# A change to a kernel

A Trainium2 kernel in raw Bass. Each change is traced through the code before it is run; then its result is given, and at the end why.

## The inputs

The reference program's inputs, by name, type and shape:

~~~text
x: float32 [2, 1024, 256]
ctx_1024: float32 [2, 64, 256]
mask_BxS2_if1: int32 [2, 64]
mask_BxS2_ik1: int32 [2, 64]
L0_attn_Wq: float32 [256, 256]
L0_attn_Wk: float32 [256, 64]
L0_attn_Wv: float32 [256, 64]
L0_attn_Wo: float32 [256, 256]
L0_xattn_Wq: float32 [256, 256]
L0_xattn_bq: float32 [256]
L0_xattn_Wk: float32 [256, 256]
L0_xattn_bk: float32 [256]
L0_xattn_Wv: float32 [256, 256]
L0_xattn_bv: float32 [256]
L0_xattn_Wo: float32 [256, 256]
L0_xattn_bo: float32 [256]
L0_ffn_gate_w: float32 [256, 8]
L0_ffn_bias: float32 [8]
L0_ffn_up_w: float32 [8, 256, 1024]
L0_ffn_up_b: float32 [8, 1024]
L0_ffn_down_w: float32 [8, 1024, 256]
L0_ffn_down_b: float32 [8, 256]
L0_ffn_sw_up: float32 [256, 1024]
L0_ffn_sb_up: float32 [1024]
L0_ffn_sw_down: float32 [1024, 256]
L0_ffn_sb_down: float32 [256]
L1_attn_time_mix_k: float32 [256]
L1_attn_time_mix_v: float32 [256]
L1_attn_time_mix_r: float32 [256]
L1_attn_time_decay: float32 [256]
L1_attn_time_first: float32 [256]
L1_attn_Wk: float32 [256, 256]
L1_attn_Wv: float32 [256, 256]
L1_attn_Wr: float32 [256, 256]
L1_attn_Wo: float32 [256, 256]
L1_attn_ln_w: float32 [256]
L1_attn_ln_b: float32 [256]
L1_xattn_Wq_w: float32 [256, 256]
L1_xattn_Wq_b: float32 [256]
L1_xattn_Wk_w: float32 [256, 256]
L1_xattn_Wk_b: float32 [256]
L1_ffn_w_gate: float32 [16, 256]
L1_ffn_w1_e: float32 [16, 128, 256]
L1_ffn_w3_e: float32 [16, 128, 256]
L1_ffn_w2_e: float32 [16, 256, 128]
L1_ffn_w1_s: float32 [256, 256]
L1_ffn_w3_s: float32 [256, 256]
L1_ffn_w2_s: float32 [256, 256]
~~~

## The kernel

This version passes the check below. Parts that the changes do not touch are left out, as marked.

~~~python
from contextlib import ExitStack
import numpy as np
import concourse.bass as bass
from concourse import mybir
F32 = mybir.dt.float32
BF16 = mybir.dt.bfloat16
I32 = mybir.dt.int32
ALU = mybir.AluOpType
ACT = mybir.ActivationFunctionType
AX_X = mybir.AxisListType.X
ds = bass.ds
P = 128
B, S, D = 2, 1024, 256
# ... lines 14 to 29 left out
    def sb(self, name, shape, dt=F32):
        return self.stack.enter_context(self.nc.sbuf_tensor(f"{self.name}_{name}", shape, dt))
    def ps(self, name, shape, dt=F32):
        return self.stack.enter_context(self.nc.psum_tensor(f"{self.name}_{name}", shape, dt))
    def sem(self, name):
        s = self.stack.enter_context(self.nc.semaphore(f"{self.name}_{name}"))
        self.sems.append(s.num)
        return s
# ... lines 38 to 57 left out
    def __init__(self, eng, sem, passed=None):
        self.eng, self.sem, self.n, self.base, self.passed = eng, sem, 0, 0, passed
# ... lines 60 to 63 left out
    def wait(self, n=None):
# ... lines 65 to 71 left out
        self.before, self.per = self.n, per
# ... lines 73 to 129 left out
        self.plan, self.base, self.at, self.count = plan, base, [], [0] * len(base)
# ... lines 131 to 139 left out
        for (what, k), (bank, n) in zip(self.plan, self.at):
            yield what, k, bank, (self.base[bank] + n if bank is not None else None)
    def value(self, step):
        bank, n = self.at[self.plan.index(step)]
        return bank, self.base[bank] + n
    def after(self, times=1):
        return [b + times * c for b, c in zip(self.base, self.count)]
def looped(plan, i, banks, uses, before=None):
# ... lines 148 to 156 left out
def attention_stage(nc, a, G, y_sb, X):
    sc = Scope(nc, "att")
    sb, ps, sem = sc.sb, sc.ps, sc.sem
# ... lines 160 to 176 left out
    XCUT = (0, S // 2, S, T)
    qkv_ready, v_read = pj.sem("qkv_ready"), pj.sem("v_read")
    parts_ready, rope_done, v_blank = pj.sem("parts_ready"), pj.sem("rope_done"), pj.sem("v_blank")
    with nc.Block() as block:
        @block.sync
        def _(sp):
            def load_x(n):
                part = slice(XCUT[n], XCUT[n + 1])
                sp.dma_start(xTb[:, :, part], a["xT"][:, :, part]).then_inc(x_in[n], 16)
# ... lines 186 to 193 left out
        def _(pool):
# ... lines 195 to 204 left out
            with pool.Fori(0, B) as b:
                for t in range(TB):
                    pool.wait_ge(parts_ready, TB * b + t + 1)
                    by_group = [m[:, t % 2, 0:NH, :].rearrange("p (g r) d -> p g (r d)", g=KVH) for m in (tcos, tsin)]
                    pool.tensor_tensor(q_sb[:, ds(KVH * b, KVH), t, :], by_group[0], by_group[1], ALU.add)
                    last = pool.tensor_tensor(k_sb[:, ds(KVH * b, KVH), t, :], tcos[:, t % 2, NH:NH + KVH, :],
# ... lines 211 to 213 left out
        def _(act):
            act.sem_inc(v_read, 2)
            act.wait_ge(v_blank, 2)
            with act.Fori(0, B) as b:
                for t in range(TB):
                    act.wait_ge(parts_ready, TB * b + t + 1)
                    act.activation(v_sb[:, ds(KVH * b, KVH), t, 0:HD],
                                   PQ[:, t % 2, 320:384].rearrange("p (g d) -> p g d", d=HD),
                                   ACT.Copy).then_inc(v_read, 1)
# ... lines 223 to 275 left out
    def build(eng, ch, i, p, ready, copies=True):
        q = q_sb[:, ds(i, 1), :, :].rearrange("p o t (r d) -> p (o t) r d", d=HD)
        k = k_sb[:, ds(i, 1), :, :].rearrange("p o t d -> p (o t) d")
# ... lines 279 to 302 left out
    with nc.Block() as block:
# ... lines 304 to 308 left out
        def _(pool):
            ch = Chain(pool, pool_chain, G.passed)
            BUILD = 8
            def copy_v(i, p):
                pool.tensor_copy(vst[p][:, :, :], v_sb[:, ds(i, 1), :, :].rearrange("p o t d -> p (o t) d")
# ... lines 314 to 346 left out
        def _(act):
# ... lines 348 to 352 left out
            act.activation(ks(2), ks(0), ACT.Copy)
            act.activation(ks(5), ks(0), ACT.Copy)
            act.activation(qs(1), qs(0), ACT.Copy)
            act.activation(qs(4), qs(0), ACT.Copy)
            act.wait_ge(dve_chain, 6)
            act.activation(ks(3), ks(1), ACT.Copy)
            act.activation(qs(3), qs(2), ACT.Copy).then_inc(stack0_ready, 1)
            def step(i, p, placed):
                for what, k, bank, value in placed.steps():
                    if what == "trm":
                        act.wait_ge(bank_ready[bank], value)
                        act.activation(qT[1 - p][MROW:P, k, :], RBb[bank][MROW:P, :],
                                       ACT.Copy).then_inc(bank_free[bank], 1)
                    if what == "trK":
                        act.wait_ge(bank_ready[bank], value)
                        act.activation(kT[buf_of(p, k)][:, :], RBb[bank], ACT.Copy).then_inc(bank_free[bank], 1)
                    if what == "trQ":
                        act.wait_ge(bank_ready[bank], value)
                        act.activation(qT[buf_of(p, k)][0:MROW, k % REP, :], RBb[bank][0:MROW, :],
                                       ACT.Copy).then_inc(bank_free[bank], 1)
# ... lines 373 to 380 left out
                    if what == "oc":
# ... lines 382 to 384 left out
                        act.activation(oT[k][:, :], OT[:, :], ACT.Copy).then_inc(ot_copied, 1)
# ... lines 386 to 392 left out
        def _(dve):
# ... lines 394 to 398 left out
            def step(i, p, placed):
                for what, k, bank, value in placed.steps():
# ... lines 401 to 418 left out
                    if what == "otr":
# ... lines 420 to 422 left out
                        y = y_sb[:, ds(i, 1), 4 * k:4 * k + 4, :].rearrange("p o t (r d) -> p (o t) r d", d=HD)
# ... lines 424 to 512 left out
class Cross0:
    SK = 64
# ... lines 515 to 518 left out
        sb = self.sc.sb
# ... lines 520 to 542 left out
        for to, name in ((self.wo, "Wo"), (self.wx_f, "WX"), (self.cT_f[:, :, :], "ctxT"), (self.mcol_i[:, :], "mask0c")):
# ... lines 544 to 549 left out
    def constants(self, pool):
# ... lines 551 to 563 left out
        for u in range(2):
            part = self.ones2[self.SK * u:self.SK * u + self.SK, :, :, :]
            ch.link(pool.affine_select(out=part, in_=part, compare_op=ALU.not_equal, fill=1.0, base=-u,
# ... lines 567 to 581 left out
        for u in range(2):
            part = slice(self.SK * u, self.SK * u + self.SK)
            ch.link(pool.tensor_copy(self.causal[part, :], self.cuts[part, u, :]))
# ... lines 585 to 616 left out
        self.at, self.count, turn = {}, [0] * 8, {ring: 0 for ring in self.RINGS}
# ... lines 618 to 628 left out
def xattn_stage(nc, a, G, y_sb, X):
    sc = Scope(nc, "xa")
    sb, ps, sem = sc.sb, sc.ps, sc.sem
    J, SK, HH, NG, NP = XJ, X.SK, X.HH, XGROUPS, XPAIRS
    W, NPT = J * P, 8
# ... lines 634 to 671 left out
    at = Banks(PLAN)
# ... lines 673 to 684 left out
        bank, n = at[step]
        eng.wait_ge(ready[bank], n)
    def drained(eng, step):
        bank, n = at[step]
        eng.wait_ge(free[bank], n)
    def acquire(eng, step):
        bank, n = at[step]
# ... lines 692 to 697 left out
    with nc.Block() as block:
# ... lines 699 to 740 left out
        def _(act):
            act.wait_ge(X.loaded, 16 * X.LOADS)
            act.activation(cT[:, :, :], X.cT_f[:, :, :], ACT.Copy)
            act.activation(wx[:, 1, :, :], X.wx_f[:, 1, :, :], ACT.Copy).then_inc(cast_a, 1)
            for what, g, k in PLAN:
# ... lines 746 to 748 left out
                if what == "k":
# ... lines 750 to 752 left out
                    act.activation(k0[:, k, :], R[:, bank, 0:B * SK], ACT.Copy).then_inc(free[bank], 1)
                    drained(act, step)
                    act.activation(k1[:, k, :], k0[:, k, :], ACT.Identity, bias=bcol[:, 1, k:k + 1]).then_inc(k_set, 1)
                    if k == 1:
                        act.activation(wx[:, 0, :, :], X.wx_f[:, 0, :, :], ACT.Copy)
                        act.activation(wx[:, 3, :, :], X.wx_f[:, 3, :, :], ACT.Copy).then_inc(cast_a, 1)
                if what == "v":
                    filled(act, step)
                    act.activation(v0[:, k, :], R[:, bank, 0:D], ACT.Copy).then_inc(free[bank], 1)
                if what == "ty":
# ... lines 763 to 765 left out
                    act.activation(yT[:, k, :], R[:, bank, :], ACT.Copy).then_inc(free[bank], 1)
# ... lines 767 to 774 left out
                if what == "tx":
# ... lines 776 to 778 left out
                    act.activation(xbT[p][:, :, :], Rb[bank].rearrange("p (k c) -> p k c", k=KD),
                                   ACT.Copy).then_inc(free[bank], 1)
                if what == "q":
                    filled(act, step)
                    act.activation(q0[:, k, :], R[:, bank, :], ACT.Copy).then_inc(free[bank], 1)
# ... lines 784 to 788 left out
                if what == "mT":
# ... lines 790 to 792 left out
                    act.activation(mT[p][:, :], Rb[bank][0:96, 0:W], ACT.Copy).then_inc(free[bank], 1)
# ... lines 794 to 799 left out
                if what == "nm":
# ... lines 801 to 803 left out
                    act.activation(num[:, k, :], R[:, NUM[k], :], ACT.Copy).then_inc(num_read, 1)
                if what == "ox":
# ... lines 806 to 808 left out
                    act.activation(o0[:, 2 * k:2 * k + 2, :], R[:, bank, :].rearrange("p (j c) -> p j c", j=2),
                                   ACT.Copy).then_inc(free[bank], 1)
# ... lines 811 to 1003 left out
class Mixture0:
    E, K, F = 8, 2, 1024
    FB = F // P
    ITEMS = T * K // P + E - 1
def moe0_stage(nc, a, G, W):
    M = Mixture0
    E, K, F, FB, N = M.E, M.K, M.F, M.FB, M.ITEMS
# ... lines 1011 to 1018 left out
    sb, ps, sem = sc.sb, sc.ps, sc.sem
# ... lines 1020 to 1031 left out
    hT = work[:, 1536:3584].rearrange("p (b m c) -> p b m c", b=2, m=FB)
    staged_up = xTf
# ... lines 1034 to 1037 left out
    def acc(t, n=1):
        part = first[:, t:t + n, :] if t < 8 else second[:, t - 8:t - 8 + n, :]
        return part.rearrange("p t c -> p (t c)")
# ... lines 1041 to 1083 left out
    bank = ps("bank", [P, 8, 512])
    UB, XB, YB = 0, 4, 6
# ... lines 1086 to 1099 left out
    staged, up_ready, gelu_done = sem("staged"), sem("up_ready"), sem("gelu_done")
    dn_ready, dn_done = sem("dn_ready"), sem("dn_done")
# ... lines 1102 to 1104 left out
    with nc.Block() as block:
# ... lines 1106 to 1168 left out
        def _(act):
            def copy_four(n):
# ... lines 1171 to 1174 left out
                act.activation(xTf[:, 0, at:at + 512], bank[:, 2 * (n % 2), :], ACT.Copy).then_inc(copied[0], 1)
# ... lines 1176 to 1183 left out
            def gelu(u):
                e = act.value_load(ids[0:1, u:u + 1], min_val=0, max_val=E - 1)
                if u >= 2:
                    act.wait_ge(dn_ready, u - 1)
                for m in range(FB):
                    if m % 4 == 0:
                        act.wait_ge(up_ready, 2 * u + m // 4 + 1)
                    last = act.activation(hT[:, u % 2, m, :], bank[:, UB + m // 4, (m % 4) * P:(m % 4 + 1) * P], ACT.Gelu,
                                          bias=ub[:, ds(e, 1), m])
                    if m % 4 == 3:
                        last.then_inc(gelu_done, 1)
            def take_rows(n):
                act.wait_ge(scored, n + 1)
                act.activation(rows[:, n, :], bank[0:E, ROWS[n % 2], :], ACT.Copy).then_inc(rows_done, 1)
# ... lines 1198 to 1217 left out
        def _(dve):
# ... lines 1219 to 1292 left out
            def keep_shared(g):
                dve.wait_ge(sh_y, g + 1)
                tt(acc(2 * g, 2).rearrange("p (t c) -> p t c", t=2), bank[:, YB + g % 2, :].rearrange("p (t c) -> p t c", t=2),
# ... lines 1296 to 1300 left out
            def stage_up(u):
                e = dve.value_load(ids[0:1, u:u + 1], min_val=0, max_val=E - 1)
                for n in range(2):
                    if u:
                        dve.wait_ge(up_ready, 2 * (u - 1) + n + 1)
                    dve.tensor_copy(staged_up[:, :, 512 * n:512 * n + 512],
                                    W.up[:, ds(e, 1), :, 512 * n:512 * n + 512].rearrange("p o k c -> p (o k) c")
                                    ).then_inc(staged, 1)
            def take_down(u):
                p = u % 2
                e = dve.value_load(ids[0:1, u:u + 1], min_val=0, max_val=E - 1)
                dve.wait_ge(dn_ready, u + 1)
                if u >= 2:
                    dve.wait_ge(stored[p], 16 * (u // 2))
                tt(yo[:, p, :], bank[:, YB + p, 0:D], db[:, ds(e, 1), :].rearrange("p o c -> p (o c)"), ALU.add
# ... lines 1316 to 1321 left out
            def add_shared(g):
                dve.wait_ge(sh_y, g + 1)
                tt(acc(2 * g, 2), bank[:, YB + g % 2, :], acc(2 * g, 2), ALU.add).then_inc(sh_kept, 1)
# ... lines 1325 to 1396 left out
        def _(pe):
# ... lines 1398 to 1449 left out
            def shared_down(g):
# ... lines 1451 to 1454 left out
                for j in range(2):
                    for m in range(FB):
                        mm = pe.matmul(bank[:, YB + g % 2, j * D:(j + 1) * D], hs[:, g % 2, m, j * P:(j + 1) * P],
# ... lines 1458 to 1469 left out
            def up(u):
                pe.wait_ge(xt_done, u + 1)
                for n in range(2):
                    pe.wait_ge(staged, 2 * u + n + 1)
                    if u:
                        pe.wait_ge(gelu_done, 2 * (u - 1) + n + 1)
                    for m in range(4):
                        at = 512 * n + P * m
                        for kk in range(KD):
                            mm = pe.matmul(bank[:, UB + n, P * m:P * (m + 1)], staged_up[:, kk, at:at + P], xT[:, u % 2, kk, :],
                                           start=(kk == 0), stop=(kk == KD - 1))
                    mm.then_inc(up_ready, 1)
            def down(u, e):
# ... lines 1483 to 1485 left out
                for m in range(FB):
                    mm = pe.matmul(bank[:, YB + u % 2, 0:D], hT[:, u % 2, m, :], W.down[:, ds(e, 1), m, :].rearrange("p o c -> p (o c)"),
                                   start=(m == 0), stop=(m == FB - 1))
                mm.then_inc(dn_ready, 1)
# ... lines 1490 to 1561 left out
        at = plan.index(step) + 1
# ... lines 1563 to 1574 left out
def recurrent_stage(nc, a, G, experts1, route):
    sc = Scope(nc, "rx")
    sb, ps, sem = sc.sb, sc.ps, sc.sem
    J, H, NQ = QJ, QJ * P, QUARTERS
    S1 = S + 1
    SK = 64
# ... lines 1581 to 1621 left out
    at = MixBanks(PLAN)
# ... lines 1623 to 1635 left out
        bank, n = at[step]
        eng.wait_ge(ready[bank], n)
    def drained(eng, step):
        bank, n = at[step]
        eng.wait_ge(free[bank], n)
    def acquire(eng, step):
        bank, n = at[step]
# ... lines 1643 to 1649 left out
    with nc.Block() as block:
# ... lines 1651 to 1699 left out
        def _(act):
# ... lines 1701 to 1703 left out
            for what, q, k in PLAN:
# ... lines 1705 to 1726 left out
                if what == "tx":
# ... lines 1728 to 1730 left out
                    act.activation(xT[:, 2 * k:2 * k + 2, :, :], R[:, bank, :].rearrange("p (t k c) -> p t k c", t=2, k=KD),
                                   ACT.Copy).then_inc(free[bank], 1)
# ... lines 1733 to 1738 left out
                if what == "ta":
# ... lines 1740 to 1742 left out
                    act.activation(aT[:, :], R[0:SK, bank, :], ACT.Copy).then_inc(free[bank], 1)
                if what == "tg" and k == 0:
                    filled(act, step)
                    act.activation(route.xTf[:, k, 512 * q:512 * (q + 1)], R[:, bank, :], ACT.Copy).then_inc(free[bank], 1)
# ... lines 1747 to 1963 left out
class Experts1:
    E, K, F = 16, 4, P
    EX = E + 2
    HALVES, TH = 2, NT // 2
    ROUTED = TH * P * K // P + E - 1
    ITEMS = HALVES * ROUTED
    LOADS = 6 + 2
    def __init__(self, nc):
        self.scope = sc = Scope(nc, "w1")
        self.UPW = KD * 2 * self.F
        self.all = sc.sb("all", [P, self.EX, self.UPW + D])
        self.w13 = self.all[:, :, 0:self.UPW].rearrange("p e (k f) -> p e k f", k=KD)
        self.w2 = self.all[:, :, self.UPW:self.UPW + D]
# ... lines 1977 to 1983 left out
class Route1:
    GR = 4
    def __init__(self, nc, W):
        self.W, GR = W, self.GR
        E, K, TH, R, HALVES = W.E, W.K, W.TH, W.ROUTED, W.HALVES
        self.CE = CE = TH * E
        self.scope = sc = Scope(nc, "r1")
        sb, sem = sc.sb, sc.sem
# ... lines 1992 to 2025 left out
    def constants(self, pool, ch):
        E, TH, R, GR = self.W.E, self.W.TH, self.W.ROUTED, self.GR
# ... lines 2028 to 2050 left out
    def choose(self, dve, ch, n, part):
# ... lines 2052 to 2054 left out
        if part == 0:
# ... lines 2056 to 2065 left out
        if part == 1:
            mine, other = bcast(self.gsum[:, :, :], 3, GR), bcast(self.gsum[:, :, :], 2, GR)
            ch.done(tt(cmp_a[:, :, :, :], other, mine, ALU.is_gt))
            ch.link(tt(cmp_b[:, :, :, :], other, mine, ALU.is_equal))
            ch.link(tt(cmp_b[:, :, :, :], cmp_b[:, :, :, :], bcast(self.low[:, :, :], 1, TH), ALU.mult))
            ch.link(tt(cmp_a[:, :, :, :], cmp_a[:, :, :, :], cmp_b[:, :, :, :], ALU.add))
            ch.link(dve.tensor_reduce(grank[:, :], cmp_a[:, :, :, :].rearrange("p t e j -> p (t e) j"), AX_X, ALU.add))
            ch.link(dve.tensor_scalar(grank[:, :], grank[:, :], 2.0, None, ALU.is_lt))
            ch.link(dve.tensor_scalar(less[:, :], grank[:, :], -1.0, None, ALU.add))
            by_group = lambda m: m[:, :].rearrange("p (t e) -> p t e", e=GR)
            ch.link(tt(by_group(ma), by_group(sg), bcast(grank[:, :], 2, GR), ALU.mult))
            ch.link(tt(by_group(ma), by_group(ma), bcast(less[:, :], 2, GR), ALU.add))
        if part == 2:
            for s in range(TH):
                ch.done(dve.max(top[:, n, s, :], ma[:, E * s:E * (s + 1)]))
            ch.wait()
            for s in range(TH):
                ch.done(dve.max_index(ix[:, s, :], top[:, n, s, :], ma[:, E * s:E * (s + 1)]))
        if part == 3:
            ch.wait()
            ch.link(dve.tensor_copy(ixf[:, :, :], ix[:, :, 0:K]))
            for r in range(K):
                last = tt(self.hot[:, n, r, :, :], bcast(ixf[:, :, r], 1, E), bcast(self.eye_e[:, :], 2, TH), ALU.is_equal)
            last.then_inc(self.hot_ready, 1)
    def locate(self, dve, ch, n, before, total):
        E, K, TH, R, tt = self.W.E, self.W.K, self.W.TH, self.W.ROUTED, dve.tensor_tensor
        incl, place, over, starts = self.incl, self.place, self.over, self.starts
        flat = lambda m: m[:, :, :].rearrange("p e t -> p (e t)")
        ch.link(dve.tensor_tensor_scan(flat(incl), flat(self.keep), total, 0.0, ALU.mult, ALU.add))
        ch.done(tt(flat(place), flat(incl), total, ALU.subtract))
        ch.link(tt(over[:, :, :], bcast(incl[:, :, TH - 1], 2, TH), bcast(self.steps[:, :], 1, E), ALU.is_gt))
        ch.done(tt(flat(place), flat(place), before, ALU.add))
        ch.link(dve.tensor_reduce(self.tiles[:, :], over[:, :, :], AX_X, ALU.add))
        ch.link(dve.tensor_tensor_scan(self.ends[:, :], self.one_f[:, :], self.tiles[:, :], 0.0, ALU.mult, ALU.add))
        ch.link(tt(starts[:, :], self.ends[:, :], self.tiles[:, :], ALU.subtract))
        ch.link(dve.tensor_scalar(starts[:, :], starts[:, :], float(P), float(P * R * n), ALU.mult, ALU.add))
        ch.link(tt(place[:, :, :], place[:, :, :], bcast(starts[:, :], 2, TH), ALU.add))
        for r in range(K):
            ch.done(tt(self.picked[:, r, :, :], self.hot[:, n, r, :, :], place[:, :, :], ALU.mult))
        ch.wait()
        ch.link(dve.tensor_reduce(self.posf[:, :, :], self.picked[:, :, :, :].rearrange("p r e t -> p r t e"), AX_X, ALU.add))
        dve.tensor_copy(self.pos[:, n, :, :], self.posf[:, :, :]).then_inc(self.pos_ready, 1)
    def owners(self, dve, ch, n):
        E, R = self.W.E, self.W.ROUTED
        past, idf = self.past, self.idf
        ch.link(dve.tensor_tensor(past[:, :, :], bcast(self.item[:, :], 2, E), bcast(self.ends[0:1, :], 1, R), ALU.is_ge))
        ch.link(dve.tensor_reduce(idf[:, :], past[:, :, :], AX_X, ALU.add))
        ch.link(dve.tensor_scalar(idf[:, :], idf[:, :], float(E - 1), None, ALU.min))
        dve.tensor_copy(self.ids[:, n, :], idf[:, :]).then_inc(self.ids_ready, 1)
    def weights_of(self, dve, ch, n):
        best, tot = self.top[:, n, :, 0:self.W.K], self.tot
        ch.link(dve.tensor_reduce(tot[:, :], best, AX_X, ALU.add))
        ch.link(dve.tensor_scalar(tot[:, :], tot[:, :], 1e-6, None, ALU.add))
        ch.link(dve.reciprocal(tot[:, :], tot[:, :]))
        ch.link(dve.tensor_tensor(self.wgt[:, n, :, :], best, bcast(tot[:, :], 2, self.W.K), ALU.mult))
    def count(self, pe, n, to):
        CE = self.CE
        for m, c in ((self.upper, 0), (self.ones, CE)):
            for r in range(self.W.K):
                mm = pe.matmul(to[:, c:c + CE], m[:, :], self.hot[:, n, r, :, :].rearrange("p e t -> p (e t)"),
                               start=(r == 0), stop=(r == self.W.K - 1))
        return mm
def moe1_stage(nc, a, G, W, route, out):
    E, K, F, TH, R = W.E, W.K, W.F, W.TH, W.ROUTED
    HALVES, J = W.HALVES, 4
    xTf, pos, ids, wgt = route.xTf, route.pos, route.ids, route.wgt
    scattered, pos_ready, ids_ready = route.scattered, route.pos_ready, route.ids_ready
    N = W.ITEMS // 2
    LAST = [(R - 1) // 2, N - 1]
    STORES = [[len(range(p, q + 1, 2)) for p in range(2)] for q in LAST]
    NX = 4
    NG = NT // J
    SCATTERS, SENT = TH * K, 2
    FIRST = NG // 2
    CE = TH * E
    Xd, Yd = a["Xd1"], a["Yd1"]
    w13, w2, gate = W.w13, W.w2, W.gate
    sc = Scope(nc, "f1")
    sb, ps, sem = sc.sb, sc.ps, sc.sem
    acc = sb("acc", [P, NT, D])
    ga = sb("ga", [P, TH, K, D])
    xin = sb("xin", [P, NX, 2, D])
# ... lines 2148 to 2154 stand in the diff
    yo = sb("yo", [P, 2, 2, D])
    gs = sb("gs", [P, 2, 512])
    hs = sb("hs", [P, 2, 2, 512])
    st = sb("st", [P, NT, 6])
    mv = sb("mv", [P, NT, 2])
    rstd = sb("rstd", [P, NT])
    half = sb("half", [P, J])
    bank = ps("bank", [P, 8, 512])
    XB, UB, SB_, YB = 0, 2, 4, 6
    x_in = [sem(f"x_in{n}") for n in range(NX)]
    stored = [sem(f"stored{p}") for p in range(2)]
    gathered = [sem(f"gathered{s}") for s in range(TH)]
    turned, copied = [sem(f"turned{k}") for k in range(KD)], [sem(f"copied{k}") for k in range(KD)]
    logits, exp_done = sem("logits"), sem("exp_done")
    sums_ready = sem("sums_ready")
    sh_gate, sh_up, sh_silu, sh_prod = sem("sh_gate"), sem("sh_up"), sem("sh_silu"), sem("sh_prod")
    sh_y, sh_added = sem("sh_y"), sem("sh_added")
    xt_ready, xt_done = sem("xt_ready"), sem("xt_done")
    staged_in, up_ready = [sem(f"staged_in{i}") for i in range(2)], sem("up_ready")
    silu_done, ht_done = sem("silu_done"), sem("ht_done")
    dn_ready, y_done = sem("dn_ready"), sem("y_done")
    weighed, var_ready, rstd_ready, normed = sem("weighed"), sem("var_ready"), sem("rstd_ready"), sem("normed")
    out_stored, c_dve, c_pool = sem("out_stored"), sem("c_dve"), sem("c_pool")
    NORMS = [(0, 4), (4, 8), (8, 10), (10, 12), (12, 14), (14, 16)]
    out_rows = out.rearrange("(t p) c -> p t c", p=P)
    with nc.Block() as block:
        @block.sync
        def _(sp):
            def load(q):
                n = q % NX
                if q >= NX:
                    sp.wait_ge(xt_ready, q - NX + 1)
                if q == 0:
                    sp.wait_ge(scattered[0], 16 * SCATTERS)
                if q == LAST[0]:
                    sp.wait_ge(scattered[1], 16 * SCATTERS)
                sp.dma_start(xin[:, n, :, :], Xd[2 * P * q:2 * P * (q + 1), :].rearrange("(i p) c -> p i c", p=P)
                             ).then_inc(x_in[n], 16)
            def keep_result(q):
                sp.wait_ge(y_done, q + 1)
                sp.dma_start(Yd[2 * P * q:2 * P * (q + 1), :].rearrange("(i p) c -> p i c", p=P), yo[:, q % 2, :, :]
                             ).then_inc(stored[q % 2], 16)
            for q in range(N + NX):
                if q < N:
                    load(q)
                if q >= NX:
                    keep_result(q - NX)
            for n, (t0, t1) in enumerate(NORMS):
                sp.wait_ge(normed, n + 1)
                sp.dma_start(out_rows[:, t0:t1, :], acc[:, t0:t1, :]).then_inc(out_stored, 16)
            sp.wait_ge(out_stored, 16 * len(NORMS))
        @block.gpsimd
        def _(pool):
            ch = Chain(pool, c_pool)
            pool.memset(half[:, :], -0.5)
            route.scatter(pool, ch, G, Xd, 0, SENT, SCATTERS, route.rest[:, 0:16])
            route.scatter(pool, ch, G, Xd, 1, 0, SCATTERS, route.rest[:, :])
            def spread(n):
                t0, t1 = NORMS[n]
                pool.wait_ge(var_ready, t1)
                ch.link(pool.tensor_scalar(rstd[:, t0:t1], mv[:, t0:t1, 1], LN_EPS, None, ALU.add))
                pool.tensor_tensor(rstd[:, t0:t1], rstd[:, t0:t1], half[:, 0:t1 - t0], ALU.pow).then_inc(rstd_ready, 1)
            for n in range(HALVES):
                for p in range(2):
                    pool.wait_ge(stored[p], 16 * STORES[n][p])
                for s in range(TH):
                    if n:
                        pool.wait_ge(weighed, s + 1)
                    for r in range(K):
                        pool.indirect_dma_start(ga[:, s, r, :], None, Yd[0:P * R * (n + 1), :],
                                                bass.IndirectOffsetOnAxis(pos[:, n, r, s:s + 1], 0)).then_inc(gathered[s], 16)
                        ch.pause(route.rest[:, 0:16] if n else route.rest[:, :])
                    if n and s == 0:
                        spread(1)
                    if n and s == 5:
                        spread(2)
                if n == 0:
                    spread(0)
                    pool.drain()
            for n in range(3, len(NORMS)):
                spread(n)
        @block.scalar
        def _(act):
            for i in range(FIRST, NG):
                act.wait_ge(turned[0], i - FIRST + 1)
                act.activation(xTf[:, 0, 512 * i:512 * (i + 1)], bank[:, XB + 2 * (i % 2), :], ACT.Copy).then_inc(copied[0], 1)
            act.wait_ge(logits, 1)
            act.activation(route.ex[:, 1, :], bank[:, SB_ + 1, 0:CE], ACT.Exp, scale=-1.0).then_inc(exp_done, 1)
            def shared_silu(m):
                act.wait_ge(sh_gate, m + 1)
                if m >= 2:
# ... lines 2246 to 2264 stand in the diff
                if q >= 2:
                    act.wait_ge(ht_done, q - 1)
                act.activation(g[:, p, :, :], bank[:, UB + p, :].rearrange("p (i s c) -> p i s c", i=2, s=2)[:, :, 0, :], ACT.Silu
                               ).then_inc(silu_done, 1)
            def result(q):
                p = q % 2
                act.wait_ge(dn_ready, q + 1)
                if q >= 2:
                    act.wait_ge(stored[p], 16 * (q // 2))
                act.activation(yo[:, p, :, :], bank[:, YB + p, :].rearrange("p (i c) -> p i c", i=2), ACT.Copy
                               ).then_inc(y_done, 1)
            for q in range(N):
# ... lines 2277 to 2284 stand in the diff
        @block.vector
        def _(dve):
            ch = Chain(dve, c_dve)
            tt = dve.tensor_tensor
            def shared_product(m):
                i, s = m // 2, m % 2
                dve.wait_ge(sh_silu, m + 1)
                dve.wait_ge(sh_up, m + 1)
                if i >= 2:
                    dve.wait_ge(sh_y, 2 * (i - 1))
                tt(hs[:, i % 2, s, :], gs[:, s, :], bank[:, 2 * s + 1, :], ALU.mult).then_inc(sh_prod, 1)
            def shared_sum(i):
                for b in range(2):
                    t = J * i + 2 * b
                    dve.wait_ge(sh_y, 2 * i + b + 1)
                    tt(acc[:, t:t + 2, :].rearrange("p t c -> p (t c)"), bank[:, YB + b, :],
                       G.x_sb[:, t:t + 2, :].rearrange("p t c -> p (t c)"), ALU.add).then_inc(sh_added, 1)
            for i in range(FIRST, NG):
                dve.wait_ge(turned[1], i - FIRST + 1)
                dve.tensor_copy(xTf[:, 1, 512 * i:512 * (i + 1)], bank[:, XB + 2 * (i % 2) + 1, :]).then_inc(copied[1], 1)
            route.owners(dve, ch, 0)
            dve.wait_ge(exp_done, 1)
            for m in range(2 * FIRST):
                shared_product(m)
                route.choose(dve, ch, 1, m)
            shared_sum(0)
            dve.wait_ge(sums_ready, 1)
            route.locate(dve, ch, 1, bank[:, SB_ + 1, 0:CE], bank[:, SB_ + 1, CE:2 * CE])
            route.owners(dve, ch, 1)
            shared_sum(1)
            for n in range(HALVES):
                route.weights_of(dve, ch, n)
            def take_x(q):
                p = q % 2
                dve.wait_ge(xt_ready, q + 1)
                if q >= 2:
                    dve.wait_ge(up_ready, q - 1)
                dve.tensor_copy(xT[:, p, :, :, :], bank[:, XB + p, :].rearrange("p (i k r) -> p i k r", i=2, k=KD)
                                ).then_inc(xt_done, 1)
            def product(q):
                p = q % 2
                dve.wait_ge(silu_done, q + 1)
                if q >= 2:
                    dve.wait_ge(dn_ready, q - 1)
# ... lines 2329 to 2341 stand in the diff
                if r == 0:
                    dve.wait_ge(gathered[s], 16 * K * (n + 1))
                    dve.wait_ge(sh_added, t // 2 + 1)
                ins = dve.scalar_tensor_tensor(acc[:, t, :], ga[:, s, r, :], wgt[:, n, s, r:r + 1], acc[:, t, :],
                                               ALU.mult, ALU.add)
                ch.link(ins)
                if r == K - 1:
                    dve.sem_inc(weighed, 1)
            def measure(t):
                ch.link(dve.bn_stats(st[:, t, :], acc[:, t, :]))
                dve.bn_aggr(mv[:, t, :], st[:, t, :]).then_inc(var_ready, 1)
            def norm(n):
                t0, t1 = NORMS[n]
                dve.wait_ge(rstd_ready, n + 1)
                for t in range(t0, t1):
                    last = dve.tensor_scalar(acc[:, t, :], acc[:, t, :], mv[:, t, 0:1], rstd[:, t:t + 1],
                                             ALU.subtract, ALU.mult)
# ... lines 2359 to 2366 stand in the diff
            when = {FROM[s] + part: (s, part) for s in range(TH - 1) for part in range(2)}
            for q in range(N):
# ... lines 2369 to 2376 stand in the diff
                    weigh(0, s, 2 * part + 1)
                    if part:
                        measure(s)
            shared_product(4)
            norm(0)
            shared_product(5)
            for r in range(K):
                weigh(0, TH - 1, r)
            measure(TH - 1)
            shared_product(6)
            shared_sum(2)
            shared_product(7)
            for s in range(TH):
                if s == 1:
                    norm(1)
                if s == 2:
                    shared_sum(3)
                for r in range(K):
                    weigh(1, s, r)
                measure(TH + s)
                if s in (5, 7):
                    norm(2 + (s - 5) // 2)
            norm(4)
            norm(5)
        @block.tensor
        def _(pe):
            def turn_group(i):
                for kk in range(KD):
                    for j in range(J):
                        mm = pe.transpose(bank[:, XB + 2 * (i % 2) + kk, j * P:(j + 1) * P],
                                          G.x_sb[:, J * i + j, kk * P:(kk + 1) * P], G.ident_f[:, :])
                    mm.then_inc(turned[kk], 1)
            def score():
                for kk in range(KD):
                    pe.wait_ge(copied[kk], NG - FIRST)
                for s in range(TH):
                    t = TH + s
                    for kk in range(KD):
                        mm = pe.matmul(bank[:, SB_ + 1, E * s:E * (s + 1)], xTf[:, kk, t * P:(t + 1) * P], gate[:, kk, :],
                                       start=(kk == 0), stop=(kk == KD - 1))
                mm.then_inc(logits, 1)
            def count():
                pe.wait_ge(route.hot_ready, 2)
                pe.wait_ge(exp_done, 1)
                route.count(pe, 1, bank[:, SB_ + 1, :]).then_inc(sums_ready, 1)
            def shared_up(m):
                i, s = m // 2, m % 2
                if m < 2:
                    for kk in range(KD):
                        pe.wait_ge(copied[kk], NG - FIRST)
                else:
                    pe.wait_ge(sh_prod, m - 1)
                for part, done in ((0, sh_gate), (1, sh_up)):
                    for kk in range(KD):
                        mm = pe.matmul(bank[:, 2 * s + part, :], w13[:, E + s, kk, F * part:F * (part + 1)],
                                       xTf[:, kk, 512 * i:512 * (i + 1)], start=(kk == 0), stop=(kk == KD - 1))
                    mm.then_inc(done, 1)
            def shared_down(i):
                pe.wait_ge(sh_prod, 2 * i + 2)
                for b in range(2):
                    if i:
                        pe.wait_ge(sh_added, 2 * (i - 1) + b + 1)
                    for j in (2 * b, 2 * b + 1):
                        for s in range(2):
                            mm = pe.matmul(bank[:, YB + b, D * (j % 2):D * (j % 2 + 1)], hs[:, i % 2, s, j * P:(j + 1) * P],
                                           w2[:, E + s, :], start=(s == 0), stop=(s == 1))
                    mm.then_inc(sh_y, 1)
            def turn_x(q):
                pe.wait_ge(x_in[q % NX], 16 * (q // NX + 1))
                if q >= 2:
                    pe.wait_ge(xt_done, q - 1)
                for i in range(2):
                    for kk in range(KD):
                        mm = pe.transpose(bank[:, XB + q % 2, (KD * i + kk) * P:(KD * i + kk + 1) * P],
                                          xin[:, q % NX, i, kk * P:(kk + 1) * P], G.ident_f[:, :])
                mm.then_inc(xt_ready, 1)
            def up(q):
                p = q % 2
                pe.wait_ge(xt_done, q + 1)
                if q >= 2:
                    pe.wait_ge(ht_done, q - 1)
                for i in range(2):
                    pe.wait_ge(staged_in[i], q + 1)
# ... lines 2460 to 2466 stand in the diff
                p = q % 2
                pe.wait_ge(ht_done, q + 1)
# ... lines 2469 to 2475 stand in the diff
                turn_group(i)
            score()
            shared_up(0)
            shared_up(1)
            shared_up(2)
            shared_down(0)
            shared_up(3)
            count()
            shared_down(1)
            pe.wait_ge(sh_prod, 2 * FIRST)
            pe.wait_ge(sh_added, 2 * FIRST)
            pe.wait_ge(pos_ready, 2)
            turn_x(0)
            turn_x(1)
            up(0)
            turn_x(2)
            for q in range(1, N):
                up(q)
                if q + 2 < N:
                    turn_x(q + 2)
                down(q - 1)
            down(N - 1)
            pe.wait_ge(xt_done, N)
            pe.wait_ge(ht_done, N)
            shared_up(4)
            shared_up(5)
            shared_up(6)
            pe.wait_ge(y_done, N)
            shared_down(2)
            shared_up(7)
            shared_down(3)
    sc.close()
    route.scope.close()
    W.scope.close()
class Weights:
    up = down = None
class Globals:
    CONSTS = 1
    def __init__(self, nc, a, sc):
        self.nc, self.a = nc, a
        self.x_sb = sc.sb("x", [P, NT, D])
        self.ident_f = sc.sb("ident_f", [P, P])
        self.ident_b = sc.sb("ident_b", [P, P], BF16)
        self.x_loaded = sc.sem("x_loaded")
        self.const_ready = sc.sem("const_ready")
        self.const_step = sc.sem("const_step")
        self.passed = sc.sem("passed")
        self.zeroed = sc.sem("zeroed")
        self.up_in, self.up_late, self.down_in = sc.sem("up_in"), sc.sem("up_late"), sc.sem("down_in")
        self.zero = sc.sb("zero", [P, D])
        self.W = None
        self.spent = []
    def causal_masks(self, sc):
        self.causal_q = sc.sb("causal_q", [P, 512])
        self.causal_k = sc.sb("causal_k", [P, P], BF16)
    def constants(self, pool):
        pool.memset(self.zero[:, :], 0.0)
        pool.memset(self.ident_f[:, :], 0.0)
        pool.memset(self.ident_b[:, :], 0.0)
        pool.memset(self.causal_q[:, :], 0.0)
        pool.memset(self.causal_k[:, :], 0.0).then_inc(self.const_step, 1)
        pool.wait_ge(self.const_step, 1)
        for ident in (self.ident_f, self.ident_b):
            pool.affine_select(out=ident[:, :], in_=ident[:, :], compare_op=ALU.not_equal, fill=1.0, base=0,
                               pattern=[[-1, P]], channel_multiplier=1)
        pool.affine_select(out=self.causal_q[:, 384:512], in_=self.causal_q[:, 384:512], compare_op=ALU.is_ge,
                           fill=NEG, base=0, pattern=[[-1, P]], channel_multiplier=1)
        pool.affine_select(out=self.causal_k[:, :], in_=self.causal_k[:, :], compare_op=ALU.is_ge,
                           fill=NEG, base=0, pattern=[[1, P]], channel_multiplier=-1).then_inc(self.const_ready, 1)
    LENT = (6, 7)
    UP_LOADS, LATE_LOADS, DOWN_LOADS = 7 * 16, 2 * 16, 8 * 16
    def prefetch_up(self, sp):
        sp.wait_ge(self.const_ready, 1)
        rows_of = self.a["Xd1"].rearrange("(n p) c -> p n c", p=P)
        sp.dma_start(rows_of, bcast(self.zero[:, :], 1, Experts1.ITEMS)).then_inc(self.zeroed, 16)
        for e in range(9):
            if e not in self.LENT:
                sp.dma_start(self.W.up[:, e, :, :], self.a["up_w"][e]).then_inc(self.up_in, 16)
    def prefetch_lent(self, sp):
        for e in self.LENT:
# ... lines 2556 to 2567 left out
    G.W = Weights()
    G.W.up = wu.sb("up", [P, 9, KD, 1024])
# ... lines 2570 to 2577 left out
    G.W.down = wd.sb("down", [P, 9, 8, D])
# ... lines 2579 to 2597 left out
def layouts(inputs):
# ... lines 2599 to 2630 left out
    F = P
    both = np.concatenate([i["L1_ffn_w1_e"], i["L1_ffn_w1_s"].reshape(2, F, D)]), np.concatenate(
        [i["L1_ffn_w3_e"], i["L1_ffn_w3_s"].reshape(2, F, D)])
    w13 = np.concatenate(both, 1).transpose(2, 0, 1)
    m["w13"] = np.ascontiguousarray(w13.reshape(KD, P, -1, 2 * F).transpose(1, 2, 0, 3))
    w2s = i["L1_ffn_w2_s"].T.reshape(2, F, D)
# ... lines 2637 to 2649 left out
~~~

## The check

Each version is built for the chip and then run in the instruction-level simulator with its race detector on. The run must end, and the outputs must be finite and agree with the reference within bounds. A version can fail by a data race, a semaphore race, a deadlock, NaN or inf, wrong values, a read of memory that it has not written, or a refusal by the build. The simulator fills memory that was never written with NaN and refuses most reads of bytes that still belong to an earlier tile.

## Change 1, to the kernel above

~~~diff
--- before.py
+++ after.py
@@ -2148,7 +2148,7 @@
     xT = sb("xT", [P, 2, 2, KD, P])
     g = sb("g", [P, 2, 2, P])
     hT = sb("hT", [P, 2, 2, P])
-    staged = sb("staged", [P, 2, 2, W.UPW + D])
+    staged = sb("staged", [P, 3, 2, W.UPW + D])
     staged_up = staged[:, :, :, 0:W.UPW].rearrange("p b i (k f) -> p b i k f", k=KD)
     staged_down = staged[:, :, :, W.UPW:W.UPW + D]
     LATE = LAST[0] + 6
@@ -2246,19 +2246,18 @@
                     act.wait_ge(sh_prod, m - 1)
                 act.activation(gs[:, m % 2, :], bank[:, 2 * (m % 2), :], ACT.Silu).then_inc(sh_silu, 1)
             def stage(q):
-                p = q % 2
                 for i in ((0,) if q < LATE else (0, 1)):
                     n, u = (2 * q + i) // R, (2 * q + i) % R
                     act.wait_ge(ids_ready, n + 1)
-                    if q >= 2:
-                        act.wait_ge(dn_ready, q - 1)
+                    if q >= 3:
+                        act.wait_ge(dn_ready, q - 2)
                     e = act.value_load(ids[0:1, n, u:u + 1], min_val=0, max_val=E - 1)
-                    act.activation(staged[:, p, i, :], W.all[:, ds(e, 1), :].rearrange("p o f -> p (o f)"), ACT.Copy
+                    act.activation(staged[:, q % 3, i, :], W.all[:, ds(e, 1), :].rearrange("p o f -> p (o f)"), ACT.Copy
                                    ).then_inc(staged_in[i], 1)
             for m in range(2 * FIRST):
                 shared_silu(m)
-            stage(0)
-            stage(1)
+            for q in range(3):
+                stage(q)
             def silu(q):
                 p = q % 2
                 act.wait_ge(up_ready, q + 1)
@@ -2277,8 +2276,8 @@
                 silu(q)
                 if q:
                     result(q - 1)
-                if q + 1 < N and q:
-                    stage(q + 1)
+                if q and q + 2 < N:
+                    stage(q + 2)
             result(N - 1)
             for m in range(2 * FIRST, 2 * NG):
                 shared_silu(m)
@@ -2329,13 +2328,12 @@
                 tt(hT[:, p, :, :], g[:, p, :, :], bank[:, UB + p, :].rearrange("p (i s c) -> p i s c", i=2, s=2)[:, :, 1, :],
                    ALU.mult).then_inc(ht_done, 1)
             def stage(q):
-                p = q % 2
                 n, u = (2 * q + 1) // R, (2 * q + 1) % R
                 dve.wait_ge(ids_ready, n + 1)
-                if q >= 2:
-                    dve.wait_ge(dn_ready, q - 1)
+                if q >= 3:
+                    dve.wait_ge(dn_ready, q - 2)
                 e = dve.value_load(ids[0:1, n, u:u + 1], min_val=0, max_val=E - 1)
-                dve.tensor_copy(staged[:, p, 1, :], W.all[:, ds(e, 1), :].rearrange("p o f -> p (o f)")
+                dve.tensor_copy(staged[:, q % 3, 1, :], W.all[:, ds(e, 1), :].rearrange("p o f -> p (o f)")
                                 ).then_inc(staged_in[1], 1)
             def weigh(n, s, r):
                 t = TH * n + s
@@ -2359,8 +2357,8 @@
                     if t < t1 - 1:
                         ch.done(last)
                 last.then_inc(normed, 1)
-            stage(0)
-            stage(1)
+            for q in range(3):
+                stage(q)
             take_x(0)
             take_x(1)
             FROM = [LAST[0] + 7 + at for at in (0, 3, 5, 8, 11, 13, 15)]
@@ -2369,8 +2367,8 @@
                 product(q)
                 if q + 2 < N:
                     take_x(q + 2)
-                if q and q + 1 < LATE:
-                    stage(q + 1)
+                if q and q + 2 < LATE:
+                    stage(q + 2)
                 if q in when:
                     s, part = when[q]
                     weigh(0, s, 2 * part)
@@ -2460,7 +2458,7 @@
                     for part in range(2):
                         at = 2 * i + part
                         for kk in range(KD):
-                            mm = pe.matmul(bank[:, UB + p, P * at:P * (at + 1)], staged_up[:, p, i, kk, F * part:F * (part + 1)],
+                            mm = pe.matmul(bank[:, UB + p, P * at:P * (at + 1)], staged_up[:, q % 3, i, kk, F * part:F * (part + 1)],
                                            xT[:, p, i, kk, :], start=(kk == 0), stop=(kk == KD - 1))
                 mm.then_inc(up_ready, 1)
             def down(q):
@@ -2469,7 +2467,7 @@
                 if q >= 2:
                     pe.wait_ge(y_done, q - 1)
                 for i in range(2):
-                    mm = pe.matmul(bank[:, YB + p, i * D:(i + 1) * D], hT[:, p, i, :], staged_down[:, p, i, :],
+                    mm = pe.matmul(bank[:, YB + p, i * D:(i + 1) * D], hT[:, p, i, :], staged_down[:, q % 3, i, :],
                                    start=True, stop=True)
                 mm.then_inc(dn_ready, 1)
             for i in range(FIRST, NG):
~~~

### Trace

1. The diff, hunk by hunk.
 - `staged` grows from `[P, 2, 2, 768]` to `[P, 3, 2, 768]`; its views `staged_up` and `staged_down` gain a slot.
 - Act `stage(q)`: slot `q % 3`, guard `dn_ready >= q - 2` from q = 3, increments of `staged_in[i]`; the prologue stages 0, 1, 2.
 - Act loop: `stage(q + 2)` instead of `stage(q + 1)`.
 - DVE `stage(q)`: same slot and guard change, one increment of `staged_in[1]`; the prologue stages 0, 1, 2.
 - DVE loop: `stage(q + 2)` while `q + 2 < LATE`.
 - PE `up` and `down` read slot `q % 3`.

2. Constants. ROUTED = 8*128*4/128 + 15 = 47, ITEMS = 94, N = 47, LAST = [23, 46], `LATE = LAST[0] + 6` = 29. UPW = 512 (KD = 2), so one staged item is 768 fp32 = 3072 bytes.

3. Space. `staged` goes from 12288 to 18432 bytes per partition, a growth of 6144. Other printed tiles of the stage: acc 16384, ga 32768, xin 8192, xT 4096, g and hT 2048 each, yo 4096, gs 4096, hs 8192, st/mv/rstd/half 592. The stage then holds 100944 bytes. `W.all` is 18*768*4 = 55296, x is 16384, xTf reaches at least 2*2048*4 = 16384. That gives 189008 before the identities, the zero tile and the small routing tiles, whose declarations are left out. The Trainium skill puts the usable size near 208 KiB, 212992 bytes. The routing tiles look like some 18 KB, so the margin is thin, but the total cannot be formed. A refusal stays possible and unproved.

4. Do the slots get reused safely? Act `stage(3)` writes slot 0, last read by `up(0)` and `down(0)`. Its guard is `dn_ready >= 1`, raised by `down(0)`, whose `mm.then_inc(dn_ready, 1)` follows both matmuls. The skill states that matmuls complete in program order, so `up(0)` is done too. Middle trip: `stage(20)` writes slot 2, last used by q = 17, and waits for `dn_ready >= 18`. Last: `stage(46)` writes slot 1, previously 43, and waits for 44. DVE has the same guard for its half. Slot reuse closes.

5. Are all items staged once? Act: prologue 0 to 2, then q = 1 gives 3, up to q = 44 giving 46. DVE: prologue 0 to 2, q = 1 gives 3, up to q = 26 giving 28. Act covers i = 1 from 29, by `(0,) if q < LATE else (0, 1)`. The counts on both `staged_in` semaphores end at 47. No gap.

6. Can it deadlock? DVE at q = 1 waits in `stage(3)` for `dn_ready >= 1`. PE order is `up(1)`, `turn_x(3)`, `down(0)`. `up(1)` needs xt_done 2 and staged 2, both from earlier DVE and Act work. `turn_x(3)` needs xt_done 2. `down(0)` needs ht_done 1. All were issued before the wait. In general DVE at trip q waits for `dn_ready >= q`, that is `down(q - 1)`, which needs `product(q - 1)`, already behind it. Act has already waited for the same value in `result(q - 1)`. No cycle.

7. `staged_in[1]` has two incrementing engines: DVE for items 0 to 28, Act for 29 to 46. What orders DVE's increment for 28 against Act's for 29? In the old code Act ran `stage(29)` in trip 28, after `silu(28)`. That waits `up_ready >= 29`, and `up(28)` waits `staged_in[1] >= 29`, which only DVE's 29 increments could supply. The handover was ordered by that chain.

8. The new code runs Act `stage(29)` in trip 27, since 27 + 2 = 29. Before it Act has met:
 - `silu(27)`: `up_ready >= 28`, so `up(27)` ran, which needs `staged_in[1] >= 28`. This proves DVE's stage 27, not 28. It also waits `ht_done >= 26`.
 - `result(26)`: `dn_ready >= 27`, so `down(26)` ran, which needs `ht_done >= 27`, meaning `product(26)` finished.
 - `stage(29)` itself: `dn_ready >= 27`, and `ids_ready >= 2`.

9. DVE trip 26 is `product(26)`, `take_x(28)`, `stage(28)`. Act's chain reaches only `product(26)`. Does any other wait pull in `stage(28)` or `take_x(28)`? `up(27)` needs `xt_done >= 28`, which is `take_x(27)`. `turn_x(29)`, which precedes `down(26)` on PE, waits `pe.wait_ge(xt_done, q - 1)` = 28, again `take_x(27)`. `down(26)` also waits `y_done >= 25`, an Act increment. `result(26)` waits `stored[0]`, which concerns stores only. None reaches DVE's `stage(28)`.

10. Consequence. After `product(26)`, DVE's `take_x(28)` plus `stage(28)` and Act's `result(26)`, i = 0 copy and i = 1 copy run concurrently. DVE's 29th increment and Act's first increment of `staged_in[1]` are unordered. The count is 28 beforehand. PE's `up(28)` has `pe.wait_ge(staged_in[i], q + 1)` = 29 for i = 1. Either increment can meet that wait. If Act's comes first, PE reads `staged_up[:, 28 % 3 = 1, 1, ...]`, which DVE may not have written for item 28, and multiplies with item 25's expert weights.

11. Would the likely timing hide it? DVE's path is a 512-column copy out of PSUM and a 768-column copy; Act's is a 512-column copy and two 768-column copies. The good order is likely in simulated time, so the values may come out right. The ambiguity of the wait remains on every schedule, because no semaphore orders the increments.

12. Is the same defect elsewhere? `staged_in[0]` is incremented by Act alone, in order. For items 30 and on, Act alone increments `staged_in[1]`. DVE's `stage(28)` is its last. The handover at 28/29 is the only place.

13. Remaining operands. `q % 3` is a Python index at build time, so 0 to 2 fits the new dimension. Engines, memory spaces and shapes of the copies and matmuls are otherwise as before. Prologue `stage(2)` needs `ids_ready >= 1`, and item 5 is below R = 47; slot 2 is fresh, and `up(2)` waits `staged_in >= 3` before reading it.

14. Weighing. The refusal for space cannot be established. The certain finding is the handover of `staged_in[1]`: staging two trips ahead moved Act's first increment before the waits that proved DVE's last one. The forecast is a report of a semaphore race on the wait for 29, with the data race on slot 1 as its companion.

Verdict before the run: it fails with a semaphore race (chance of passing: 8 in 100).

### Result

The version failed with a semaphore race.

~~~text
SemaphoreRace: Activation (I-18391) increments semaphore 148:f1_staged_in1 from 29 to 30 and is not ordered after PE (I-21055)'s wait for it >= 29, which can be met by DVE (I-19947) (incremented it to 29) and also by this update: on hardware the wait may pass after either.
~~~

## Trying a fix

Steps 7 to 10 found it: Activation's increment of `f1_staged_in1` from 29 to 30 is `stage(29)`, DVE's to 29 is `stage(28)`, and PE's wait is in `up(28)`. Act must first wait for DVE's 29 counts, which keeps the three-slot staging.

~~~diff
--- before.py
+++ after.py
@@ -2248,4 +2248,6 @@
             def stage(q):
                 for i in ((0,) if q < LATE else (0, 1)):
+                    if i and q == LATE:
+                        act.wait_ge(staged_in[1], LATE)
                     n, u = (2 * q + i) // R, (2 * q + i) % R
                     act.wait_ge(ids_ready, n + 1)
~~~

Before Act's first increment, only DVE can raise `staged_in[1]` to 29, so Act's increment to 30 follows every count that PE's wait needs. Later increments stay in Act's order. The new wait closes no cycle: DVE's trip 26 needs `silu(26)`, `turn_x(28)`, `up(26)` and `down(25)`, none of which depends on Act's `stage(29)`. A second fault hidden by the first report remains the main risk. Chance of passing: 93 in 100.

The patched version passed the check.

The run confirms that one wait is enough for the check; the patched version was not run on a chip. The patch cures the fault. It gives up one overlap: Act's i = 1 copy of item 29 may no longer run beside DVE's `stage(28)`. "Act must first wait" is too strong: leaving that half of item 29 in trip 28, after `silu(28)`, would also order the increment.

## Why change 1 failed

The message reports a breach of this rule: an increment may not be able to meet a wait that another engine's increment is meant to meet, unless it is ordered after that wait or after the increments that the wait counts. Before the change, `silu(28)` stood between the wait of `up(28)` and Act's first increment. The failing version was not run on a chip. The Trainium skill says engines synchronize only through semaphores, so there PE could read slot 1 too early.

The trace in hindsight. The forecast semaphore race came; the message names no data race beside it. Steps 7 to 10 decided the case and hold. The open doubt of step 3 is settled: the build accepted the 6144 added bytes, and the patched version keeps them. Its "some 18 KB" for the routing tiles was a guess over left-out declarations. Step 11 called the good order likely, and in the run DVE did increment first.

To carry over. When work is moved to an earlier place and one of its semaphores changes its producing engine partway, check at the handover that the later producer's first increment still follows the wait for the earlier producer's last one, or that last increment itself.
